# A change to a kernel

A Trainium2 kernel in raw Bass. Each change is traced through the code before it is run; then its result is given, and at the end why.

## The inputs

From the reference program:

~~~python
kernel_name = 'mk_recurrent_d1_jaxref_r4_9e49bf'
~~~

The reference program's inputs, by name, type and shape:

~~~text
L0_attn_hidden_states: float32 [4, 512, 512]
L0_attn_slope_rate: float32 [16, 1, 1]
L0_attn_w_qkv: float32 [6144, 512]
L0_attn_w_gate: float32 [2048, 512]
L0_attn_w_out: float32 [512, 2048]
L0_attn_norm_w: float32 [2048]
L0_ffn_router_weight: float32 [64, 512]
L0_ffn_router_bias: float32 [64]
L0_ffn_expert_bias: float32 [64, 512]
~~~

## The kernel

This version passes the check below. Parts that the changes do not touch are left out, as marked.

~~~python
from contextlib import ExitStack
import numpy as np
import concourse.bass as bass
from concourse import mybir
ALU = mybir.AluOpType
ACT = mybir.ActivationFunctionType
F32 = mybir.dt.float32
F32R = mybir.dt.float32r
AX = mybir.AxisListType.X
P = 128
B, N, H = 4, 512, 512
NH, HD = 16, 128
KT = H // P
PAIRS = NH // 2
E = 64
TOP = 8
NX = 6
TAKEN = -3e38
LN_EPS = 1e-5
RMS_EPS = 1e-6
QK0, VV, QK1, GG, OO = range(5)
QK = (QK0, QK1)
CW = (512, 384, 256, 128)
CP = (0, 512, 896, 1152)
CS = (0, 512, 1024, 1280)
class Lane:
    def __init__(self, sem):
        self.sem, self.count, self.queue, self.known = sem, 0, [], {}
    def wait_list(self, after):
        need = {}
        for ev in after:
# ... lines 32 to 43 left out
        return [(lane.sem, v) for lane, v in need.items()]
    def do(self, make, *after, mark=True):
        self.queue.append((self.wait_list([a for a in after if a]), make, (self.sem, 1) if mark else None))
        if not mark:
            return None
        self.count += 1
        known = dict(self.known)
        known[self] = self.count
        return (self, self.count, known)
    def dma(self, port, out, in_, *after):
        def make(eng):
            return eng.dma_start(out, in_)
        self.queue.append((self.wait_list([a for a in after if a]), make, (port.sem, 16)))
        port.count += 16
        known = dict(self.known)
        known[port] = port.count
        return (port, port.count, known)
# ... lines 61 to 70 left out
class Ring:
    def __init__(self, n):
        self.free = [(i, ()) for i in range(n)]
    def take(self):
        return self.free.pop(0)
    def give(self, i, *evs):
        self.free.append((i, evs))
def build(nc, x, w, slope, norm_w, rw, rb, eb, ident_in, steps_in, out):
    gscr = nc.dram_tensor("gscr", (B * N, H), F32, kind="Internal").ap()
    dscr = nc.dram_tensor("dscr", (NH, P + N), F32, kind="Internal").ap()
    dtab = nc.dram_tensor("dtab", (NH, P, N), F32, kind="Internal").ap()
    with ExitStack() as ctx:
        def sb(name, shape, dt=F32):
            return ctx.enter_context(nc.sbuf_tensor(name, shape, dt))
        def sem(name):
            return ctx.enter_context(nc.semaphore(name))
        xh, xl = sb("xh", [P, 3, KT, N], F32R), sb("xl", [P, 3, KT, N], F32R)
        wh, wl = sb("wh", [P, 5, 1024], F32R), sb("wl", [P, 5, 1024], F32R)
        vh, vl = sb("vh", [P, 6, 256], F32R), sb("vl", [P, 6, 256], F32R)
        qh, ql = sb("qh", [P, N], F32R), sb("ql", [P, N], F32R)
        kh, kl = sb("kh", [P, N], F32R), sb("kl", [P, N], F32R)
        ph, pl = sb("ph", [P, 1280], F32R), sb("pl", [P, 1280], F32R)
        zh, zl = sb("zh", [P, 2, N], F32R), sb("zl", [P, 2, N], F32R)
        rh, rl = sb("rh", [P, KT, E], F32R), sb("rl", [P, KT, E], F32R)
        eh, el = sb("eh", [P, H], F32R), sb("el", [P, H], F32R)
        whl, wT = sb("whl", [P, 2 * E], F32R), sb("wT", [P, P], F32R)
        raw = sb("raw", [P, 2, 1024])
        T = sb("T", [P, 4, N])
        D = sb("D", [P, 2, 2, N])
        sg = sb("sg", [P, 2, N])
        yacc = sb("yacc", [P, 2, 4, H])
        ss = sb("ss", [P, 2, N])
        sq = sb("sq", [P, 2, N])
        xs = sb("xs", [P, NX, H])
        lg = sb("lg", [P, 4, E])
        ex = sb("ex", [P, 4, E])
        en = sb("en", [P, 4, E])
        rest = sb("rest", [P, E])
        wt = sb("wt", [P, E])
        ident = sb("ident", [P, P])
        ebase = sb("ebase", [P, E])
        mhalf = sb("mhalf", [P, 4])
        ones = sb("ones", [P, 1])
        dexp = sb("dexp", [P, E])
        dval = sb("dval", [P, E])
        dzero = sb("dzero", [NH, P])
        sl = sb("sl", [P, 1])
        nw = sb("nw", [P, NH])
        rbias = sb("rbias", [E, 1])
        st = sb("st", [P, 4, 6])
        mv = sb("mv", [P, 16, 2])
        ve = sb("ve", [P, 16])
        rstd = sb("rstd", [P, 16])
        mx = sb("mx", [P, 4])
        top = sb("top", [P, TOP])
        es = sb("es", [P, 4])
# ... lines 127 to 129 left out
        ro = sb("ro", [P, 2, 4])
        psR = ctx.enter_context(nc.psum_tensor("psR", [P, 4, 512], F32))
        psS = ctx.enter_context(nc.psum_tensor("psS", [P, 1536], F32))
        psO = ctx.enter_context(nc.psum_tensor("psO", [P, 512], F32))
        pe, act, dve, pool = (Lane(sem(n)) for n in ("pe_done", "act_done", "dve_done", "pool_done"))
        sp = Lane(None)
        xs_port = [Port(sem(f"xs{i}")) for i in range(NX)]
        raw_port = [Port(sem(f"raw{i}")) for i in range(2)]
        d_port = [Port(sem(f"d{i}")) for i in range(2)]
        y_port = [[Port(sem(f"y{i}_{t}")) for t in range(4)] for i in range(2)]
        dscr_port = Port(sem("dscr_w"))
        def once(name, dst, src, *after):
            return sp.dma(Port(sem(name)), dst, src, *after)
        ring = Ring(4)
        tring = Ring(4)
        xring = Ring(NX)
        rring = Ring(2)
        sqring = Ring(2)
        def f32(ap):
            return ap.bitcast(F32)
        def mm(o, l, r, start, stop):
            return lambda e: e.matmul(o, l, r, start=start, stop=stop)
        def group(o, ops, after):
            for i, (l, r) in enumerate(ops):
                ev = pe.do(mm(o, l, r, i == 0, i == len(ops) - 1), *(after if i == 0 else ()),
                           mark=i == len(ops) - 1)
            return ev
        ln_ev = {}
        def load_x(tt):
            i, free = xring.take()
            return i, sp.dma(xs_port[i], xs[:, i, :], x[tt * P:(tt + 1) * P, :], *free)
        def stat(tt, i, ld):
            e = dve.do(lambda v: v.bn_stats(st[:, tt % 4, :], xs[:, i, :]), ld)
            e = dve.do(lambda v: v.bn_aggr(mv[:, tt, :], st[:, tt % 4, :]), e)
            e = dve.do(lambda v: v.tensor_scalar(ve[:, tt:tt + 1], mv[:, tt, 1:2], LN_EPS, None, ALU.add), e)
            ln_ev[tt] = pool.do(lambda g: g.tensor_tensor(rstd[:, tt:tt + 1], ve[:, tt:tt + 1], mhalf[:, 0:1],
                                                          ALU.pow), e, mhalf_ev)
        def normalise(tt, i, ld):
            return dve.do(lambda v: v.tensor_scalar(xs[:, i, :], xs[:, i, :], mv[:, tt, 0:1], rstd[:, tt:tt + 1],
                                                    ALU.subtract, ALU.mult), ld, ln_ev[tt])
        x_ready, x_used = {}, {}
        def xpose(tt, i, nx, slot, prev_use=None):
            t = tt % 4
            bank, free = ring.take()
            for k in range(KT):
                ev = pe.do(lambda e, k=k: e.transpose(psR[:, bank, k * P:(k + 1) * P], xs[:, i, k * P:(k + 1) * P],
                                                      ident[:, :]), *((nx, ident_ev) + free if k == 0 else ()),
                           mark=k == KT - 1)
            xring.give(i, ev)
            src = psR[:, bank, :].rearrange("p (k t) -> p k t", k=KT)
            dh, dl = xh[:, slot, :, t * P:(t + 1) * P], xl[:, slot, :, t * P:(t + 1) * P]
            hi = act.do(lambda a: a.activation(dh, src, ACT.Copy), ev, prev_use)
            lo = dve.do(lambda v: v.tensor_sub(dl, src, f32(dh)), hi)
            ring.give(bank, lo)
            x_ready[slot] = lo
        seq = list(range(PAIRS)) + list(range(PAIRS - 2, -1, -1))
        to_load = [(0, p) for p in (QK0, VV, GG, QK1, OO)]
        to_load += [(wi, p) for wi in range(1, len(seq)) for p in (VV, QK0, GG, QK1, OO)]
        w_ready, w_used, loaded = {}, {}, {}
        def load_piece():
            if to_load:
                wi, piece = to_load.pop(0)
                i, free = rring.take()
                loaded[(wi, piece)] = i, sp.dma(raw_port[i], raw[:, i, :], w[seq[wi], piece], *free)
        def split_piece(wi, piece):
            i, ld = loaded.pop((wi, piece))
            def half(a, b):
                hi = act.do(lambda e: e.activation(wh[:, piece, a:b], raw[:, i, a:b], ACT.Copy),
                            ld, w_used.get(piece))
                return dve.do(lambda e: e.tensor_sub(wl[:, piece, a:b], raw[:, i, a:b], f32(wh[:, piece, a:b])), hi)
            half(0, 512)
            lo = half(512, 1024)
            w_ready[piece] = lo
            rring.give(i, lo)
            load_piece()
        d_ready, d_used = {}, {}
        dtab_ev = {}
        def shift_decay(p0, p1):
            src = bass.AP(tensor=dscr.tensor, offset=2 * p0 * (P + N) + P,
                          ap=[[P + N, 2 * (p1 - p0)], [-1, P], [1, N]])
            ev = once(f"dtab{p0}", dtab[2 * p0:2 * p1], src, *dscr_ev)
            for p in range(p0, p1):
                dtab_ev[p] = ev
        def load_decay(wi):
            p = seq[wi]
            d_ready[wi] = sp.dma(d_port[wi % 2], D[:, wi % 2, :, :],
                                 dtab[2 * p:2 * p + 2].rearrange("h j t -> j h t"), d_used.get(wi - 2), dtab_ev[p])
        def project(slot, piece, off):
            bank, free = ring.take()
            ws = [slice(off + k * P, off + (k + 1) * P) for k in range(KT)]
            ops = [(wh[:, piece, ws[k]], xh[:, slot, k, :]) for k in range(KT)]
            ops += [(wh[:, piece, ws[k]], xl[:, slot, k, :]) for k in range(KT)]
            ops += [(wl[:, piece, ws[k]], xh[:, slot, k, :]) for k in range(KT)]
            ev = group(psR[:, bank, :], ops, (x_ready[slot], w_ready[piece]) + free)
            w_used[piece] = x_used[slot] = ev
            return bank, ev
        owed = []
        def settle():
            while owed:
                owed.pop(0)()
        def silu(bank, ev, hi_ap, lo_ap, done):
            t, free = tring.take()
            e = act.do(lambda a: a.activation(T[:, t, :], psR[:, bank, :], ACT.Sigmoid), ev, *free)
            e = dve.do(lambda v: v.tensor_mul(T[:, t, :], psR[:, bank, :], T[:, t, :]), e)
            ring.give(bank, e)
            settle()
            def split():
                hi = act.do(lambda a: a.activation(hi_ap, T[:, t, :], ACT.Copy), e)
                ready[done] = lo = dve.do(lambda v: v.tensor_sub(lo_ap, T[:, t, :], f32(hi_ap)), hi)
                tring.give(t, lo)
            owed.append(split)
        ready = {}
        def vslot(s, t):
            return (s % 2) * 2 + t if t < 2 else 2 + t
        def values(s, t0, slot):
            bank, free = ring.take()
            for j in range(2):
                tk = slice((t0 + j) * P, (t0 + j + 1) * P)
                wv = [slice(k * 256, k * 256 + 256) for k in range(KT)]
                ops = [(xh[:, slot, k, tk], wh[:, VV, wv[k]]) for k in range(KT)]
                ops += [(xh[:, slot, k, tk], wl[:, VV, wv[k]]) for k in range(KT)]
                ops += [(xl[:, slot, k, tk], wh[:, VV, wv[k]]) for k in range(KT)]
                ev = group(psR[:, bank, j * 256:j * 256 + 256], ops,
                           (x_ready[slot], w_ready[VV]) + free if j == 0 else ())
            w_used[VV] = x_used[slot] = ev
            i = vslot(s, t0)
            silu(bank, ev, vh[:, i:i + 2, :].rearrange("p t n -> p (t n)"),
                 vl[:, i:i + 2, :].rearrange("p t n -> p (t n)"), ("v", s, t0 // 2))
        s_free = [None]
        def scores(qk_ready):
            evs = []
            for c in range(4):
                ks, o = slice(c * P, (c + 1) * P), psS[:, CS[c]:CS[c] + CW[c]]
                ops = [(kh[:, ks], qh[:, c * P:]), (kh[:, ks], ql[:, c * P:]), (kl[:, ks], qh[:, c * P:])]
                evs.append(group(o, ops, (qk_ready, s_free[0]) if c == 0 else ()))
            return [evs[0], evs[1], evs[3], evs[3]]
        def decayed(evs, wi, hh):
            done, pend = [None] * 4, None
            def finish(c, t, e):
                o = slice(CP[c], CP[c] + CW[c])
                e = act.do(lambda a: a.activation(ph[:, o], T[:, t, :CW[c]], ACT.Copy), e)
                e = dve.do(lambda v: v.tensor_sub(pl[:, o], T[:, t, :CW[c]], f32(ph[:, o])), e)
                tring.give(t, e)
                done[c] = e
            def decay(c, t, free):
                return dve.do(lambda v: v.tensor_mul(T[:, t, :CW[c]], psS[:, CS[c]:CS[c] + CW[c]],
                                                     D[:, wi % 2, hh, :CW[c]]), evs[c], d_ready[wi], *free)
            for c in range(4):
                t, free = tring.take()
                e = decay(c, t, free)
                settle()
                if pend:
                    finish(*pend)
                pend = (c, t, e)
            s_free[0] = d_used[wi] = e
            finish(*pend)
            return done
        o_free, sg_free, ss_ev = [()], {}, {}
# ... lines 288 to 297 left out
        def gated(u, s, hh, head, ev, sig, first):
            t, free = tring.take()
            z = dve.do(lambda v: v.scalar_tensor_tensor(T[:, t, :], psO[:, :], nw[:, head:head + 1],
                                                        sg[:, u % 2, :], ALU.mult, ALU.mult),
                       ev, sig, nw_ev, *free)
            sg_free[u] = z
            settle()
            j, qfree = sqring.take()
            q = act.do(lambda a: a.activation(sq[:, j, :], psO[:, :], ACT.Square), z, *qfree)
            o_free[0] = (z, q)
            def split():
                hi = act.do(lambda a: a.activation(zh[:, hh, :], T[:, t, :], ACT.Copy), z)
                ready["z"] = lo = dve.do(lambda v: v.tensor_sub(zl[:, hh, :], T[:, t, :], f32(zh[:, hh, :])), hi)
                tring.give(t, lo)
            owed.append(split)
            y = s % 2
            if first:
                a = pool.do(lambda g: g.tensor_copy(ss[:, y, :], sq[:, j, :]), q, ss_ev.get(y))
# ... lines 316 to 318 left out
            sqring.give(j, a)
        def gate(u, slot, hh):
            bank, ev = project(slot, GG, hh * 512)
            e = act.do(lambda a: a.activation(sg[:, u % 2, :], psR[:, bank, :], ACT.Sigmoid), ev, sg_free.get(u - 2))
            ring.give(bank, e)
            return e
        y_ev = {}
        def rms(y):
            for t in range(4):
                ev = pe.do(mm(psO[:, t:t + 1], ss[:, y, t * P:(t + 1) * P], ones[:, :], True, True),
                           *((ss_ev[y], ones_ev) + o_free[0] if t == 0 else ()), mark=t == 3)
            ss_ev[y] = ev
            e = dve.do(lambda v: v.tensor_scalar(vo[:, y, :], psO[:, 0:4], 1.0 / (NH * HD), RMS_EPS,
                                                 ALU.mult, ALU.add), ev)
            o_free[0] = (e,)
            rms_ev[y] = pool.do(lambda g: g.tensor_tensor(ro[:, y, :], vo[:, y, :], mhalf[:, :], ALU.pow),
                                e, mhalf_ev)
        rms_ev, held = {}, {}
        def out_tile(bank, t, heads, after):
            tk = slice(t * P, (t + 1) * P)
            for hh in heads:
                wo = slice(hh * 512, hh * 512 + 512)
                ops = [(zh[:, hh, tk], wh[:, OO, wo]), (zh[:, hh, tk], wl[:, OO, wo]), (zl[:, hh, tk], wh[:, OO, wo])]
                for j, (l, r) in enumerate(ops):
                    ev = pe.do(mm(psR[:, bank, :], l, r, hh == 0 and j == 0, hh == 1 and j == 2),
                               *(after if hh == heads[0] and j == 0 else ()), mark=j == 2)
            w_used[OO] = ev
            return ev
        def add_tile(y, t, bank, ev, first):
            acc = yacc[:, y, t, :]
            if first:
                e = dve.do(lambda v: v.tensor_copy(acc, psR[:, bank, :]), ev, y_ev.get((y, t)))
            else:
                e = dve.do(lambda v: v.tensor_add(acc, psR[:, bank, :], acc), ev, y_ev.get((y, t)))
            ring.give(bank, e)
            y_ev[(y, t)] = e
        def project_out(y, first):
            for t in range(4):
                bank, free = ring.take()
                ev = out_tile(bank, t, (0, 1), (ready["z"], w_ready[OO]) + free)
                add_tile(y, t, bank, ev, first)
        def fetch(tt, late=False):
            rows = slice(tt * P, (tt + 1) * P)
            if late:
                i, free = rring.take()
                ld = sp.dma(raw_port[i], raw[:, i, 0:512], x[rows, :], *free)
                ld = sp.dma(raw_port[i], raw[:, i, 512:1024], gscr[rows, :], g_ev[tt], *free)
                held[tt] = raw[:, i, 0:512], raw[:, i, 512:1024], (ld,), lambda e: rring.give(i, e)
            else:
                i, ldx = load_x(tt)
                j, free = xring.take()
                ldg = sp.dma(xs_port[j], xs[:, j, :], gscr[rows, :], g_ev[tt], *free)
                def give(e):
                    xring.give(i, e)
                    xring.give(j, e)
                held[tt] = xs[:, i, :], xs[:, j, :], (ldx, ldg), give
        def finish_tile(y, tt):
            t = tt % 4
            acc = yacc[:, y, t, :]
            xt, gt, landed, give = held.pop(tt)
            e = dve.do(lambda v: v.scalar_tensor_tensor(acc, acc, ro[:, y, t:t + 1], gt, ALU.mult, ALU.mult),
                       y_ev[(y, t)], rms_ev[y], *landed)
            e = dve.do(lambda v: v.tensor_add(acc, acc, xt), e)
            give(e)
            y_ev[(y, t)] = sp.dma(y_port[y][t], out[tt * P:(tt + 1) * P, :], acc, e)
        lg_ev, ex_ev, g_ev, rt = {}, {}, {}, {}
        def router_logits(b, slot):
            bank, free = ring.take()
            ops = [(rh[:, k, :], xh[:, slot, k, :]) for k in range(KT)]
            ops += [(rh[:, k, :], xl[:, slot, k, :]) for k in range(KT)]
            ops += [(rl[:, k, :], xh[:, slot, k, :]) for k in range(KT)]
            ev = group(psR[:E, bank, :], ops, (x_ready[slot], r_ready) + free)
            x_used[slot] = ev
            t, tfree = xring.take()
            e = act.do(lambda a: a.activation(xs[:E, t, :], psR[:E, bank, :], ACT.Identity, bias=rbias[:, :]),
                       ev, rbias_ev, *tfree)
            ring.give(bank, e)
            rt["logits"] = t, e
        def router_shift(b):
            t, e = rt["logits"]
            bank2, free = ring.take()
            for k in range(4):
                ev = pe.do(lambda p, k=k: p.transpose(psR[:, bank2, k * E:(k + 1) * E], xs[:E, t, k * P:(k + 1) * P],
                                                      ident[:E, :E]), *((e,) + free if k == 0 else ()), mark=k == 3)
            xring.give(t, ev)
            src = psR[:, bank2, 0:4 * E].rearrange("p (t e) -> p t e", t=4)
            e = dve.do(lambda v: v.tensor_reduce(mx[:, :], src, AX, ALU.max), ev, rt.get("mx"))
            for k in range(4):
                e2 = dve.do(lambda v, k=k: v.tensor_scalar(lg[:, k, :], psR[:, bank2, k * E:(k + 1) * E],
                                                           mx[:, k:k + 1], None, ALU.subtract),
                            e, rt.get("top_done"))
            rt["mx"] = e2
            ring.give(bank2, e2)
            lg_ev[b] = e2
        def router_exp(b):
            prev = rt.get("top_done")
            e1 = act.do(lambda a: a.activation(ex[:, :, :], lg[:, :, :], ACT.Sigmoid), lg_ev[b], prev)
            e2 = act.do(lambda a: a.activation(en[:, :, :], lg[:, :, :], ACT.Sigmoid, scale=-1.0), lg_ev[b], prev)
            e = dve.do(lambda v: v.reciprocal(en[:, :, :], en[:, :, :]), e2)
            ex_ev[b] = e = dve.do(lambda v: v.tensor_mul(ex[:, :, :], ex[:, :, :], en[:, :, :]), e, e1)
            e = dve.do(lambda v: v.tensor_reduce(es[:, :], ex[:, :, :], AX, ALU.add), e, prev)
            rt["sums"] = dve.do(lambda v: v.reciprocal(ra[:, 4 * b:4 * b + 4, 1], es[:, :]), e)
        def router_top(tt):
            b, k = divmod(tt, 4)
# ... lines 423 to 432 left out
        def router_turn(tt):
# ... lines 434 to 438 left out
            rt["wT"] = e
        def router_out(tt, i, ld):
            bank, free = ring.take()
            ev = group(psR[:, bank, :], [(wT[:, :], eh[:, :]), (wT[:, :], el[:, :])], (rt["wT"], e_ready) + free)
# ... lines 443 to 454 left out
        mhalf_ev = pool.do(lambda g: g.memset(mhalf[:, :], -0.5))
        ebase_ev = pool.do(lambda g: g.memset(ebase[:, :], float(np.e)))
        ones_ev = pool.do(lambda g: g.memset(ones[:, :], 1.0))
        z_ev = pool.do(lambda g: g.memset(dzero[:, :], 0.0))
        act.do(lambda a: a.activation(T[:, 0, 0:1], ones[:, :], ACT.Sigmoid), ones_ev)
        first_x = [load_x(t) for t in range(4)]
        ident_ev = once("ident_in", ident[:, :], ident_in)
        load_piece()
        sl_ev = once("slope_in", sl[:, :], bass.AP(tensor=slope.tensor, offset=0, ap=[[1, NH], [0, 8], [1, 1]]))
        dexp_ev = once("steps_in", dexp[:, :], steps_in)
        load_piece()
        nw_ev = once("nw_in", nw[:, :], norm_w)
        rbias_ev = once("rb_in", rbias[:, :], rb)
        second_x = [load_x(4 + t) for t in range(2)]
        for t in range(4):
            stat(t, *first_x[t])
        normal = [normalise(t, *first_x[t]) for t in range(4)]
        split_piece(0, QK0)
        for t in range(4):
            xpose(t, first_x[t][0], normal[t], 0)
        second_x += [load_x(6 + t) for t in range(2)]
        e = pool.do(lambda g: g.tensor_scalar(dexp[:, :], dexp[:, :], sl[:, :], None, ALU.mult), sl_ev, dexp_ev)
        def decay_powers(c0, c1):
            for i in range(c0, c1, 8):
                ev = pool.do(lambda g, i=i: g.tensor_tensor(dval[:, i:i + 8], ebase[:, i:i + 8], dexp[:, i:i + 8],
                                                            ALU.pow), e, ebase_ev)
            return ev
        decay_powers(0, 40)
        split_piece(0, VV)
        for t in range(4):
            stat(4 + t, *second_x[t])
        normal = [normalise(4 + t, *second_x[t]) for t in range(4)]
        dscr_ev = (
            sp.dma(dscr_port, bass.AP(tensor=dscr.tensor, offset=0, ap=[[P + N, NH], [1, P]]), dzero[:, :], z_ev),
            sp.dma(dscr_port, bass.AP(tensor=dscr.tensor, offset=P, ap=[[P + N, NH], [E, 8], [1, E]]), dval[:, :],
                   decay_powers(40, E)),
        )
        shift_decay(0, 1)
        load_decay(0)
        split_piece(0, GG)
        order = [(p, b) for p in range(PAIRS) for b in (0, 1)]
        order += [(p, b) for p in range(PAIRS - 1, -1, -1) for b in (2, 3)]
        S = len(order)
        wi_of = [s // 2 if s < 16 else (s - 2) // 2 for s in range(S)]
        xslot = {0: 0, 1: 1, 2: 2, 3: 0}
        pend = {}
        def later(u, fn):
            pend.setdefault(u, []).append(fn)
        def prep_tile(tt, u, slot):
            later(u - 2.5, lambda: held.__setitem__(tt, load_x(tt)))
            later(u - 2, lambda: stat(tt, *held[tt]))
            later(u - 1, lambda: held.__setitem__(tt, (held[tt][0], normalise(tt, *held[tt]))))
            later(u, lambda: xpose(tt, *held[tt], slot, x_used.get(slot)))
        def router(b, u):
            slot = xslot[b]
            later(u, lambda: router_logits(b, slot))
            later(u + 1, lambda: router_shift(b))
            later(u + 2, lambda: router_exp(b))
            for t in range(4):
                tt, v = b * 4 + t, u + 3 + 2 * t
                later(v, lambda tt=tt: router_top(tt))
                later(v + 0.5, lambda tt=tt: held.__setitem__(tt, load_x(tt)))
                later(v + 1.2, lambda tt=tt: router_turn(tt))
                later(v + 1, lambda tt=tt: router_out(tt, *held[tt]))
        router(0, 4)
        router(1, 14)
        for t in range(4):
            prep_tile(8 + t, 19 + 2 * t, 2)
            prep_tile(12 + t, (30, 30, 31, 32)[t], 0)
        def finish(u, tt, after, late=False):
            later(u + 0.5, lambda: fetch(tt, late))
            if after:
                later(after, lambda: finish_tile(tt // 4 % 2, tt))
        for t in range(4):
            finish(30 + t // 2, t, 31 + t // 2)
            finish(32 + t // 2, 4 + t, 33 + t // 2)
            finish(61 + t // 2, 8 + t, (62.9, 63)[t // 2], t > 1)
            finish(62 if t == 0 else 63, 12 + t, None, t == 3)
        router(2, 34)
        router(3, 44)
        def load_router():
            i, free = xring.take()
            held["r"] = i, sp.dma(xs_port[i], xs[:, i, 0:KT * E], rw, *free)
            j, free = xring.take()
            ld = sp.dma(xs_port[j], xs[0:E, j, :], eb, *free)
            held["e"] = j, sp.dma(xs_port[j], xs[E:P, j, :], eb, ld)
        def split_router():
            nonlocal r_ready, e_ready
            i, ld = held.pop("r")
            src = xs[:, i, 0:KT * E].rearrange("p (k e) -> p k e", k=KT)
            hi = act.do(lambda a: a.activation(rh[:, :, :], src, ACT.Copy), ld)
            r_ready = dve.do(lambda v: v.tensor_sub(rl[:, :, :], src, f32(rh[:, :, :])), hi)
            xring.give(i, r_ready)
            j, ld = held.pop("e")
            hi = act.do(lambda a: a.activation(eh[:, :], xs[:, j, :], ACT.Copy), ld)
            e_ready = dve.do(lambda v: v.tensor_sub(el[:, :], xs[:, j, :], f32(eh[:, :])), hi)
            xring.give(j, e_ready)
        r_ready = e_ready = None
        later(1.5, load_router)
        later(3, split_router)
        def hook(u):
            for fn in pend.pop(u, ()):
                fn()
        p_ready = None
        sig = {}
        def finish_head(u):
            s, hh = divmod(u, 2)
            p, b = order[s]
            ev = mix(s, hh, p_ready)
            gated(u, s, hh, 2 * p + hh, ev, sig[u], p == (0 if s < 16 else PAIRS - 1) and hh == 0)
        for s in range(S):
# ... lines 566 to 569 left out
            for hh in range(2):
                u = 2 * s + hh
                hook(u - 0.1)
                bank, ev = project(slot, QK[hh], 0)
                silu(bank, ev, kh[:, :], kl[:, :], "k")
                bank, ev = project(slot, QK[hh], 512)
                silu(bank, ev, qh[:, :], ql[:, :], "q")
                if u > 0:
                    finish_head(u - 1)
                if new_pair and hh == 0:
                    split_piece(wi, GG)
                if last_of_pair and hh == 1:
                    split_piece(wi + 1, QK0)
                hook(u + 0.2)
                if s == 0 and hh == 0:
                    values(0, 0, slot)
                    values(0, 2, slot)
                elif hh == 0:
                    values(s, 2, slot)
                elif s + 1 < S:
                    values(s + 1, 0, xslot[order[s + 1][1]])
                if s == 0 and hh == 0:
                    for t in range(4):
                        xpose(4 + t, second_x[t][0], normal[t], 1)
                    split_piece(0, QK1)
                if u == 2 * S - 1:
                    sig[u] = gate(u, slot, hh)
                evs = scores(ready["q"])
                p_ready = decayed(evs, wi, hh)
                if u < 2 * S - 1:
                    sig[u] = gate(u, slot, hh)
                if new_pair:
                    split_piece(wi, (QK1, OO)[hh])
                if s == 0 and hh == 0:
                    split_piece(0, OO)
                    shift_decay(1, PAIRS)
                if s == 0 and hh == 0 or new_pair and hh == 1:
                    if wi + 1 < len(seq):
                        load_decay(wi + 1)
# ... lines 609 to 618 left out
        settle()
        tiles = [ring.take() for t in range(4)]
        for t, (bank, free) in enumerate(tiles):
            out_tile(bank, t, (0,), (ready["z"], w_ready[OO]) + free)
        finish_head(2 * S - 1)
        settle()
        evs = []
        for t, (bank, _) in enumerate(tiles):
            evs.append(out_tile(bank, t, (1,), (ready["z"],)))
            if t == 1:
                rms(y)
        for t in range(4):
            add_tile(y, t, tiles[t][0], evs[t], False)
        for t in range(4):
            finish_tile(y, b * 4 + t)
        assert not pend
        ends = [y_ev[(y, t)] for y in range(2) for t in range(4)]
        with nc.Block() as block:
            @block.tensor
# ... lines 638 to 655 left out
def kernel(L0_attn_hidden_states, L0_attn_slope_rate, L0_attn_w_qkv, L0_attn_w_gate, L0_attn_w_out, L0_attn_norm_w,
# ... lines 657 to 665 left out
    for i, piece in enumerate(QK):
# ... lines 667 to 671 left out
    arrays = {
# ... lines 673 to 680 left out
        "steps_in": -np.tile(np.arange(N, dtype=np.float32).reshape(8, E), (NH, 1)),
    }
    nc = _bacc.Bacc("TRN2", target_bir_lowering=False, num_devices=1)
    args = {n: nc.dram_tensor(n, a.shape, mybir.dt.from_np(a.dtype), kind="ExternalInput").ap()
            for n, a in arrays.items()}
    out = nc.dram_tensor("out_0_dram", (B * N, H), F32, kind="ExternalOutput").ap()
# ... lines 687 to 690 left out
~~~

## The check

Each version is built for the chip and then run in the instruction-level simulator with its race detector on. The run must end, and the outputs must be finite and agree with the reference within bounds. A version can fail by a data race, a semaphore race, a deadlock, NaN or inf, wrong values, a read of memory that it has not written, or a refusal by the build. The simulator fills memory that was never written with NaN and refuses most reads of bytes that still belong to an earlier tile. The race detector takes semaphore waits and drains, with what follows from them, as order. Queue order serves between TensorE's matmuls and transposes, except in the row-tile case below; on another engine it does not order a compute instruction's write after an earlier compute instruction's read, whatever the distance. It also counts as data races, when nothing orders them, two engines on one PSUM bank and 32-partition quadrant, reads included; two matmuls from different row tiles of one tiling mode into one bank and quadrant; and two Pool instructions in which different Q7 cores both read or both write the same 16 partitions, the cores being counted from each operand's start partition. A wait on an engine's compute instruction covers its earlier compute instructions. Most reads of SBUF or PSUM bytes last written under another tensor's name are refused, padding included.

## Change 1, to the kernel above

~~~diff
--- before.py
+++ after.py
@@ -16,6 +16,7 @@
 TOP = 8
 NX = 6
 TAKEN = -3e38
+WARM = 3
 LN_EPS = 1e-5
 RMS_EPS = 1e-6
 QK0, VV, QK1, GG, OO = range(5)
@@ -91,7 +92,7 @@
         kh, kl = sb("kh", [P, N], F32R), sb("kl", [P, N], F32R)
         ph, pl = sb("ph", [P, 1280], F32R), sb("pl", [P, 1280], F32R)
         zh, zl = sb("zh", [P, 2, N], F32R), sb("zl", [P, 2, N], F32R)
-        rh, rl = sb("rh", [P, KT, E], F32R), sb("rl", [P, KT, E], F32R)
+        rhl = sb("rhl", [P, KT, 2 * E], F32R)
         eh, el = sb("eh", [P, H], F32R), sb("el", [P, H], F32R)
         whl, wT = sb("whl", [P, 2 * E], F32R), sb("wT", [P, P], F32R)
         raw = sb("raw", [P, 2, 1024])
@@ -116,7 +117,7 @@
         dzero = sb("dzero", [NH, P])
         sl = sb("sl", [P, 1])
         nw = sb("nw", [P, NH])
-        rbias = sb("rbias", [E, 1])
+        rbias = sb("rbias", [P, 1])
         st = sb("st", [P, 4, 6])
         mv = sb("mv", [P, 16, 2])
         ve = sb("ve", [P, 16])
@@ -149,59 +150,73 @@
             return ap.bitcast(F32)
         def mm(o, l, r, start, stop):
             return lambda e: e.matmul(o, l, r, start=start, stop=stop)
-        def group(o, ops, after):
+        def group(o, ops, after, then={}):
             for i, (l, r) in enumerate(ops):
-                ev = pe.do(mm(o, l, r, i == 0, i == len(ops) - 1), *(after if i == 0 else ()),
+                ev = pe.do(mm(o, l, r, i == 0, i == len(ops) - 1), *(after if i == 0 else ()), *then.get(i, ()),
                            mark=i == len(ops) - 1)
             return ev
         ln_ev = {}
         def load_x(tt):
             i, free = xring.take()
             return i, sp.dma(xs_port[i], xs[:, i, :], x[tt * P:(tt + 1) * P, :], *free)
-        def stat(tt, i, ld):
-            e = dve.do(lambda v: v.bn_stats(st[:, tt % 4, :], xs[:, i, :]), ld)
+        def moments(tt, i, ld):
+            return dve.do(lambda v: v.bn_stats(st[:, tt % 4, :], xs[:, i, :]), ld)
+        def spread(tt, e):
             e = dve.do(lambda v: v.bn_aggr(mv[:, tt, :], st[:, tt % 4, :]), e)
             e = dve.do(lambda v: v.tensor_scalar(ve[:, tt:tt + 1], mv[:, tt, 1:2], LN_EPS, None, ALU.add), e)
             ln_ev[tt] = pool.do(lambda g: g.tensor_tensor(rstd[:, tt:tt + 1], ve[:, tt:tt + 1], mhalf[:, 0:1],
                                                           ALU.pow), e, mhalf_ev)
+        def stat(tt, i, ld):
+            spread(tt, moments(tt, i, ld))
         def normalise(tt, i, ld):
             return dve.do(lambda v: v.tensor_scalar(xs[:, i, :], xs[:, i, :], mv[:, tt, 0:1], rstd[:, tt:tt + 1],
                                                     ALU.subtract, ALU.mult), ld, ln_ev[tt])
-        x_ready, x_used = {}, {}
-        def xpose(tt, i, nx, slot, prev_use=None):
-            t = tt % 4
-            bank, free = ring.take()
+        x_ready, x_hi, x_used = {}, {}, {}
+        def turn(i, nx, in_psO=False):
+            bank, free = (None, o_free[0]) if in_psO else ring.take()
+            dst = psO if in_psO else psR[:, bank, :]
             for k in range(KT):
-                ev = pe.do(lambda e, k=k: e.transpose(psR[:, bank, k * P:(k + 1) * P], xs[:, i, k * P:(k + 1) * P],
+                ev = pe.do(lambda e, k=k: e.transpose(dst[:, k * P:(k + 1) * P], xs[:, i, k * P:(k + 1) * P],
                                                       ident[:, :]), *((nx, ident_ev) + free if k == 0 else ()),
                            mark=k == KT - 1)
             xring.give(i, ev)
-            src = psR[:, bank, :].rearrange("p (k t) -> p k t", k=KT)
+            return bank, ev
+        def place(tt, bank, ev, slot, prev_use=None):
+            t = tt % 4
+            src = (psO[:, :] if bank is None else psR[:, bank, :]).rearrange("p (k t) -> p k t", k=KT)
             dh, dl = xh[:, slot, :, t * P:(t + 1) * P], xl[:, slot, :, t * P:(t + 1) * P]
             hi = act.do(lambda a: a.activation(dh, src, ACT.Copy), ev, prev_use)
             lo = dve.do(lambda v: v.tensor_sub(dl, src, f32(dh)), hi)
-            ring.give(bank, lo)
-            x_ready[slot] = lo
+            if bank is None:
+                o_free[0] = (lo,)
+            else:
+                ring.give(bank, lo)
+            x_ready[slot] = x_ready[(slot, t)] = lo
+            x_hi[(slot, t)] = hi
+        def xpose(tt, i, nx, slot, prev_use=None):
+            place(tt, *turn(i, nx), slot, prev_use)
         seq = list(range(PAIRS)) + list(range(PAIRS - 2, -1, -1))
-        to_load = [(0, p) for p in (QK0, VV, GG, QK1, OO)]
+        to_load = [(0, p) for p in (VV, QK0, GG, QK1, OO)]
         to_load += [(wi, p) for wi in range(1, len(seq)) for p in (VV, QK0, GG, QK1, OO)]
-        w_ready, w_used, loaded = {}, {}, {}
+        w_ready, w_hi, w_used, loaded = {}, {}, {}, {}
         def load_piece():
             if to_load:
                 wi, piece = to_load.pop(0)
                 i, free = rring.take()
                 loaded[(wi, piece)] = i, sp.dma(raw_port[i], raw[:, i, :], w[seq[wi], piece], *free)
+        def split_half(wi, piece, c):
+            i, ld = loaded[(wi, piece)]
+            cs = slice(c * 512, c * 512 + 512)
+            w_hi[(piece, c)] = hi = act.do(lambda e: e.activation(wh[:, piece, cs], raw[:, i, cs], ACT.Copy),
+                                           ld, w_used.get(piece))
+            w_ready[(piece, c)] = lo = dve.do(
+                lambda e: e.tensor_sub(wl[:, piece, cs], raw[:, i, cs], f32(wh[:, piece, cs])), hi)
+            if c == 1:
+                rring.give(i, lo)
+                load_piece()
         def split_piece(wi, piece):
-            i, ld = loaded.pop((wi, piece))
-            def half(a, b):
-                hi = act.do(lambda e: e.activation(wh[:, piece, a:b], raw[:, i, a:b], ACT.Copy),
-                            ld, w_used.get(piece))
-                return dve.do(lambda e: e.tensor_sub(wl[:, piece, a:b], raw[:, i, a:b], f32(wh[:, piece, a:b])), hi)
-            half(0, 512)
-            lo = half(512, 1024)
-            w_ready[piece] = lo
-            rring.give(i, lo)
-            load_piece()
+            split_half(wi, piece, 0)
+            split_half(wi, piece, 1)
         d_ready, d_used = {}, {}
         dtab_ev = {}
         def shift_decay(p0, p1):
@@ -220,7 +235,7 @@
             ops = [(wh[:, piece, ws[k]], xh[:, slot, k, :]) for k in range(KT)]
             ops += [(wh[:, piece, ws[k]], xl[:, slot, k, :]) for k in range(KT)]
             ops += [(wl[:, piece, ws[k]], xh[:, slot, k, :]) for k in range(KT)]
-            ev = group(psR[:, bank, :], ops, (x_ready[slot], w_ready[piece]) + free)
+            ev = group(psR[:, bank, :], ops, (x_ready[slot], w_ready[(piece, off // 512)]) + free)
             w_used[piece] = x_used[slot] = ev
             return bank, ev
         owed = []
@@ -249,8 +264,12 @@
                 ops = [(xh[:, slot, k, tk], wh[:, VV, wv[k]]) for k in range(KT)]
                 ops += [(xh[:, slot, k, tk], wl[:, VV, wv[k]]) for k in range(KT)]
                 ops += [(xl[:, slot, k, tk], wh[:, VV, wv[k]]) for k in range(KT)]
-                ev = group(psR[:, bank, j * 256:j * 256 + 256], ops,
-                           (x_ready[slot], w_ready[VV]) + free if j == 0 else ())
+                if s == 0 and t0 == j == 0:
+                    then = {0: (x_hi[(slot, 0)], w_hi[(VV, 0)]), 2: (w_hi[(VV, 1)],),
+                            4: (w_ready[(VV, 1)],), 8: (x_ready[(slot, 0)],)}
+                else:
+                    then = {0: (x_ready[(slot, t0 + j)], w_ready[(VV, 1)])}
+                ev = group(psR[:, bank, j * 256:j * 256 + 256], ops, free if j == 0 else (), then)
             w_used[VV] = x_used[slot] = ev
             i = vslot(s, t0)
             silu(bank, ev, vh[:, i:i + 2, :].rearrange("p t n -> p (t n)"),
@@ -301,15 +320,18 @@
                                                         sg[:, u % 2, :], ALU.mult, ALU.mult),
                        ev, sig, nw_ev, *free)
             sg_free[u] = z
-            settle()
-            j, qfree = sqring.take()
-            q = act.do(lambda a: a.activation(sq[:, j, :], psO[:, :], ACT.Square), z, *qfree)
-            o_free[0] = (z, q)
             def split():
                 hi = act.do(lambda a: a.activation(zh[:, hh, :], T[:, t, :], ACT.Copy), z)
                 ready["z"] = lo = dve.do(lambda v: v.tensor_sub(zl[:, hh, :], T[:, t, :], f32(zh[:, hh, :])), hi)
                 tring.give(t, lo)
-            owed.append(split)
+            settle()
+            if u == 2 * S - 1:
+                split()
+            else:
+                owed.append(split)
+            j, qfree = sqring.take()
+            q = act.do(lambda a: a.activation(sq[:, j, :], psO[:, :], ACT.Square), z, *qfree)
+            o_free[0] = (z, q)
             y = s % 2
             if first:
                 a = pool.do(lambda g: g.tensor_copy(ss[:, y, :], sq[:, j, :]), q, ss_ev.get(y))
@@ -355,11 +377,16 @@
         def project_out(y, first):
             for t in range(4):
                 bank, free = ring.take()
-                ev = out_tile(bank, t, (0, 1), (ready["z"], w_ready[OO]) + free)
+                ev = out_tile(bank, t, (0, 1), (ready["z"], w_ready[(OO, 1)]) + free)
                 add_tile(y, t, bank, ev, first)
-        def fetch(tt, late=False):
+        def fetch(tt, where=xs):
             rows = slice(tt * P, (tt + 1) * P)
-            if late:
+            if where is D:
+                i, used = len(seq) % 2, d_used[len(seq) - 2]
+                sp.dma(d_port[i], D[:, i, 0, :], x[rows, :], used)
+                ld = sp.dma(d_port[i], D[:, i, 1, :], gscr[rows, :], g_ev[tt], used)
+                held[tt] = D[:, i, 0, :], D[:, i, 1, :], (ld,), lambda e: None
+            elif where is raw:
                 i, free = rring.take()
                 ld = sp.dma(raw_port[i], raw[:, i, 0:512], x[rows, :], *free)
                 ld = sp.dma(raw_port[i], raw[:, i, 512:1024], gscr[rows, :], g_ev[tt], *free)
@@ -381,41 +408,54 @@
             e = dve.do(lambda v: v.tensor_add(acc, acc, xt), e)
             give(e)
             y_ev[(y, t)] = sp.dma(y_port[y][t], out[tt * P:(tt + 1) * P, :], acc, e)
+        def scale_tile(y, tt, bank, ev):
+            acc = yacc[:, y, tt % 4, :]
+            xt, gt, landed, give = held[tt]
+            e = dve.do(lambda v: v.tensor_mul(acc, psR[:, bank, :], gt), ev, *landed)
+            ring.give(bank, e)
+            y_ev[(y, tt % 4)] = e
+        def finish_scaled_tile(y, tt):
+            t = tt % 4
+            acc = yacc[:, y, t, :]
+            xt, gt, landed, give = held.pop(tt)
+            e = dve.do(lambda v: v.scalar_tensor_tensor(acc, acc, ro[:, y, t:t + 1], xt, ALU.mult, ALU.add),
+                       y_ev[(y, t)], rms_ev[y])
+            y_ev[(y, t)] = sp.dma(y_port[y][t], out[tt * P:(tt + 1) * P, :], acc, e)
         lg_ev, ex_ev, g_ev, rt = {}, {}, {}, {}
         def router_logits(b, slot):
             bank, free = ring.take()
-            ops = [(rh[:, k, :], xh[:, slot, k, :]) for k in range(KT)]
-            ops += [(rh[:, k, :], xl[:, slot, k, :]) for k in range(KT)]
-            ops += [(rl[:, k, :], xh[:, slot, k, :]) for k in range(KT)]
-            ev = group(psR[:E, bank, :], ops, (x_ready[slot], r_ready) + free)
+            ops = [(rhl[:, k, :], xh[:, slot, k, :]) for k in range(KT)]
+            ops += [(rhl[:, k, :], xl[:, slot, k, :]) for k in range(KT)]
+            ev = group(psR[:, bank, :], ops, (x_ready[slot], r_ready) + free)
             x_used[slot] = ev
             t, tfree = xring.take()
-            e = act.do(lambda a: a.activation(xs[:E, t, :], psR[:E, bank, :], ACT.Identity, bias=rbias[:, :]),
-                       ev, rbias_ev, *tfree)
+            e = act.do(lambda a: a.activation(xs[:, t, :], psR[:, bank, :], ACT.Identity, bias=rbias[:, :]),
+                       ev, rbias_ev, rzero_ev, *tfree)
             ring.give(bank, e)
             rt["logits"] = t, e
         def router_shift(b):
             t, e = rt["logits"]
             bank2, free = ring.take()
             for k in range(4):
-                ev = pe.do(lambda p, k=k: p.transpose(psR[:, bank2, k * E:(k + 1) * E], xs[:E, t, k * P:(k + 1) * P],
-                                                      ident[:E, :E]), *((e,) + free if k == 0 else ()), mark=k == 3)
+                ev = pe.do(lambda p, k=k: p.transpose(psR[:, bank2, k * P:(k + 1) * P], xs[:, t, k * P:(k + 1) * P],
+                                                      ident[:, :]), *((e,) + free if k == 0 else ()), mark=k == 3)
             xring.give(t, ev)
-            src = psR[:, bank2, 0:4 * E].rearrange("p (t e) -> p t e", t=4)
-            e = dve.do(lambda v: v.tensor_reduce(mx[:, :], src, AX, ALU.max), ev, rt.get("mx"))
+            src = psR[:, bank2, :].rearrange("p (t e) -> p t e", t=4)
+            e = act.do(lambda a: a.activation(en[:, :, :], src[:, :, E:2 * E], ACT.Copy), ev, rt.get("en_free"))
+            e = dve.do(lambda v: v.tensor_add(lg[:, :, :], src[:, :, 0:E], en[:, :, :]), e, rt.get("top_done"))
+            ring.give(bank2, e)
+            e = dve.do(lambda v: v.tensor_reduce(mx[:, :], lg[:, :, :], AX, ALU.max), e, rt.get("mx"))
             for k in range(4):
-                e2 = dve.do(lambda v, k=k: v.tensor_scalar(lg[:, k, :], psR[:, bank2, k * E:(k + 1) * E],
-                                                           mx[:, k:k + 1], None, ALU.subtract),
-                            e, rt.get("top_done"))
+                e2 = dve.do(lambda v, k=k: v.tensor_scalar(lg[:, k, :], lg[:, k, :], mx[:, k:k + 1], None,
+                                                           ALU.subtract), e)
             rt["mx"] = e2
-            ring.give(bank2, e2)
             lg_ev[b] = e2
         def router_exp(b):
             prev = rt.get("top_done")
             e1 = act.do(lambda a: a.activation(ex[:, :, :], lg[:, :, :], ACT.Sigmoid), lg_ev[b], prev)
             e2 = act.do(lambda a: a.activation(en[:, :, :], lg[:, :, :], ACT.Sigmoid, scale=-1.0), lg_ev[b], prev)
             e = dve.do(lambda v: v.reciprocal(en[:, :, :], en[:, :, :]), e2)
-            ex_ev[b] = e = dve.do(lambda v: v.tensor_mul(ex[:, :, :], ex[:, :, :], en[:, :, :]), e, e1)
+            ex_ev[b] = rt["en_free"] = e = dve.do(lambda v: v.tensor_mul(ex[:, :, :], ex[:, :, :], en[:, :, :]), e, e1)
             e = dve.do(lambda v: v.tensor_reduce(es[:, :], ex[:, :, :], AX, ALU.add), e, prev)
             rt["sums"] = dve.do(lambda v: v.reciprocal(ra[:, 4 * b:4 * b + 4, 1], es[:, :]), e)
         def router_top(tt):
@@ -455,8 +495,9 @@
         mhalf_ev = pool.do(lambda g: g.memset(mhalf[:, :], -0.5))
         ebase_ev = pool.do(lambda g: g.memset(ebase[:, :], float(np.e)))
         ones_ev = pool.do(lambda g: g.memset(ones[:, :], 1.0))
+        rzero_ev = pool.do(lambda g: g.memset(rbias[E:P, :], 0.0), ones_ev)
         z_ev = pool.do(lambda g: g.memset(dzero[:, :], 0.0))
-        act.do(lambda a: a.activation(T[:, 0, 0:1], ones[:, :], ACT.Sigmoid), ones_ev)
+        act.do(lambda a: a.activation(es[:, 0:1], ones[:, :], ACT.Sigmoid), ones_ev)
         first_x = [load_x(t) for t in range(4)]
         ident_ev = once("ident_in", ident[:, :], ident_in)
         load_piece()
@@ -464,34 +505,44 @@
         dexp_ev = once("steps_in", dexp[:, :], steps_in)
         load_piece()
         nw_ev = once("nw_in", nw[:, :], norm_w)
-        rbias_ev = once("rb_in", rbias[:, :], rb)
+        rbias_ev = once("rb_in", rbias[0:E, :], rb)
         second_x = [load_x(4 + t) for t in range(2)]
+        idle, _ = tring.take()
+        e = dve.do(lambda v: v.memset(T[:, idle, :], 0.0))
+        for i in range(WARM):
+            ev = pe.do(mm(psS[:, 0:512], T[:, idle, 0:P], T[:, idle, :], True, True), e)
+        tring.give(idle, ev)
+        m = [moments(t, *first_x[t]) for t in range(2)]
+        normal, turned = [], []
         for t in range(4):
-            stat(t, *first_x[t])
-        normal = [normalise(t, *first_x[t]) for t in range(4)]
+            spread(t, m[t])
+            if t < 2:
+                m.append(moments(t + 2, *first_x[t + 2]))
+            if t > 0:
+                normal.append(normalise(t - 1, *first_x[t - 1]))
+                turned.append(turn(first_x[t - 1][0], normal[t - 1]))
+        normal.append(normalise(3, *first_x[3]))
+        turned.append(turn(first_x[3][0], normal[3], True))
+        split_half(0, VV, 0)
+        second_x += [load_x(6 + t) for t in range(2)]
+        split_half(0, VV, 1)
+        place(0, *turned[0], 0)
+        place(1, *turned[1], 0)
+        place(2, *turned[2], 0)
+        place(3, *turned[3], 0)
         split_piece(0, QK0)
-        for t in range(4):
-            xpose(t, first_x[t][0], normal[t], 0)
-        second_x += [load_x(6 + t) for t in range(2)]
         e = pool.do(lambda g: g.tensor_scalar(dexp[:, :], dexp[:, :], sl[:, :], None, ALU.mult), sl_ev, dexp_ev)
-        def decay_powers(c0, c1):
-            for i in range(c0, c1, 8):
-                ev = pool.do(lambda g, i=i: g.tensor_tensor(dval[:, i:i + 8], ebase[:, i:i + 8], dexp[:, i:i + 8],
-                                                            ALU.pow), e, ebase_ev)
-            return ev
-        decay_powers(0, 40)
-        split_piece(0, VV)
-        for t in range(4):
+        dval_ev = pool.do(lambda g: g.tensor_tensor(dval[:, :], ebase[:, :], dexp[:, :], ALU.pow), e, ebase_ev)
+        for t in range(2):
             stat(4 + t, *second_x[t])
-        normal = [normalise(4 + t, *second_x[t]) for t in range(4)]
+        split_piece(0, GG)
         dscr_ev = (
             sp.dma(dscr_port, bass.AP(tensor=dscr.tensor, offset=0, ap=[[P + N, NH], [1, P]]), dzero[:, :], z_ev),
             sp.dma(dscr_port, bass.AP(tensor=dscr.tensor, offset=P, ap=[[P + N, NH], [E, 8], [1, E]]), dval[:, :],
-                   decay_powers(40, E)),
+                   dval_ev),
         )
         shift_decay(0, 1)
         load_decay(0)
-        split_piece(0, GG)
         order = [(p, b) for p in range(PAIRS) for b in (0, 1)]
         order += [(p, b) for p in range(PAIRS - 1, -1, -1) for b in (2, 3)]
         S = len(order)
@@ -521,15 +572,15 @@
         for t in range(4):
             prep_tile(8 + t, 19 + 2 * t, 2)
             prep_tile(12 + t, (30, 30, 31, 32)[t], 0)
-        def finish(u, tt, after, late=False):
-            later(u + 0.5, lambda: fetch(tt, late))
+        def finish(u, tt, after, where=xs):
+            later(u + 0.5, lambda: fetch(tt, where))
             if after:
                 later(after, lambda: finish_tile(tt // 4 % 2, tt))
         for t in range(4):
             finish(30 + t // 2, t, 31 + t // 2)
             finish(32 + t // 2, 4 + t, 33 + t // 2)
-            finish(61 + t // 2, 8 + t, (62.9, 63)[t // 2], t > 1)
-            finish(62 if t == 0 else 63, 12 + t, None, t == 3)
+            finish(61, 8 + t, (62.9, 62.9, 63, None)[t], raw if t == 3 else xs)
+            finish((61, 61, 62.4, 62.4)[t], 12 + t, None, (raw, D, xs, xs)[t])
         router(2, 34)
         router(3, 44)
         def load_router():
@@ -542,8 +593,8 @@
             nonlocal r_ready, e_ready
             i, ld = held.pop("r")
             src = xs[:, i, 0:KT * E].rearrange("p (k e) -> p k e", k=KT)
-            hi = act.do(lambda a: a.activation(rh[:, :, :], src, ACT.Copy), ld)
-            r_ready = dve.do(lambda v: v.tensor_sub(rl[:, :, :], src, f32(rh[:, :, :])), hi)
+            hi = act.do(lambda a: a.activation(rhl[:, :, 0:E], src, ACT.Copy), ld)
+            r_ready = dve.do(lambda v: v.tensor_sub(rhl[:, :, E:2 * E], src, f32(rhl[:, :, 0:E])), hi)
             xring.give(i, r_ready)
             j, ld = held.pop("e")
             hi = act.do(lambda a: a.activation(eh[:, :], xs[:, j, :], ACT.Copy), ld)
@@ -570,38 +621,52 @@
             for hh in range(2):
                 u = 2 * s + hh
                 hook(u - 0.1)
+                if u == 0:
+                    values(0, 0, slot)
+                    values(0, 2, slot)
                 bank, ev = project(slot, QK[hh], 0)
                 silu(bank, ev, kh[:, :], kl[:, :], "k")
+                if u == 0:
+                    stat(6, *second_x[2])
                 bank, ev = project(slot, QK[hh], 512)
                 silu(bank, ev, qh[:, :], ql[:, :], "q")
+                if u == 1:
+                    sig[u] = gate(u, slot, hh)
+                    for t in range(2):
+                        xpose(4 + t, second_x[t][0], normal[t], 1)
                 if u > 0:
                     finish_head(u - 1)
+                if u == 1:
+                    for t in range(2, 4):
+                        xpose(4 + t, second_x[t][0], normal[t], 1)
                 if new_pair and hh == 0:
                     split_piece(wi, GG)
                 if last_of_pair and hh == 1:
                     split_piece(wi + 1, QK0)
                 hook(u + 0.2)
                 if s == 0 and hh == 0:
-                    values(0, 0, slot)
-                    values(0, 2, slot)
+                    settle()
+                    sig[u] = gate(u, slot, hh)
+                    stat(7, *second_x[3])
+                    split_piece(0, QK1)
                 elif hh == 0:
                     values(s, 2, slot)
                 elif s + 1 < S:
                     values(s + 1, 0, xslot[order[s + 1][1]])
-                if s == 0 and hh == 0:
-                    for t in range(4):
-                        xpose(4 + t, second_x[t][0], normal[t], 1)
-                    split_piece(0, QK1)
                 if u == 2 * S - 1:
                     sig[u] = gate(u, slot, hh)
+                    settle()
                 evs = scores(ready["q"])
+                if u == 0:
+                    normal = [normalise(4 + t, *second_x[t]) for t in range(4)]
                 p_ready = decayed(evs, wi, hh)
-                if u < 2 * S - 1:
+                if 1 < u < 2 * S - 1:
                     sig[u] = gate(u, slot, hh)
                 if new_pair:
                     split_piece(wi, (QK1, OO)[hh])
+                if s == 0 and hh == 1:
+                    split_piece(0, OO)
                 if s == 0 and hh == 0:
-                    split_piece(0, OO)
                     shift_decay(1, PAIRS)
                 if s == 0 and hh == 0 or new_pair and hh == 1:
                     if wi + 1 < len(seq):
@@ -619,18 +684,18 @@
         settle()
         tiles = [ring.take() for t in range(4)]
         for t, (bank, free) in enumerate(tiles):
-            out_tile(bank, t, (0,), (ready["z"], w_ready[OO]) + free)
+            out_tile(bank, t, (0,), (ready["z"], w_ready[(OO, 1)]) + free)
         finish_head(2 * S - 1)
-        settle()
-        evs = []
+        finish_tile((S - 2) % 2, order[S - 2][1] * 4 + 3)
         for t, (bank, _) in enumerate(tiles):
-            evs.append(out_tile(bank, t, (1,), (ready["z"],)))
-            if t == 1:
+            pe.do(mm(psR[:, bank, :], ident[:, :], yacc[:, y, t, :], False, False), y_ev[(y, t)], mark=False)
+        for t, (bank, _) in enumerate(tiles):
+            ev = out_tile(bank, t, (1,), (ready["z"],))
+            scale_tile(y, b * 4 + t, bank, ev)
+            if t == 0:
                 rms(y)
         for t in range(4):
-            add_tile(y, t, tiles[t][0], evs[t], False)
-        for t in range(4):
-            finish_tile(y, b * 4 + t)
+            finish_scaled_tile(y, b * 4 + t)
         assert not pend
         ends = [y_ev[(y, t)] for y in range(2) for t in range(4)]
         with nc.Block() as block:
~~~

### Trace

1. Hunks in order.
- `WARM = 3`. `rh`, `rl` merge into `rhl` [P,4,128]. `rbias` grows to [P,1].
- `group` gains per-op waits `then`. `stat` splits into `moments`/`spread`, `xpose` into `turn`/`place`, with `psO` as an optional target.
- The load order starts VV, QK0. `split_half` keys `w_ready`, `w_hi` by (piece, half). `project`, `values`, `project_out` use those keys.
- `gated`: the last head splits `z` before the Square.
- `fetch` can land in `D` or `raw`. New `scale_tile`, `finish_scaled_tile`.
- Router: 128-partition logits, full transposes, `en` holds the low half, `rt["en_free"]`.
- Prologue: `rbias[E:P]` memset, dummy Sigmoid into `es`, warm matmuls into `psS[:, 0:512]`, interleaved statistics, one `dval` pow.
- `finish` times, main-loop order at u=0, 1, 63, tail with an identity matmul of `yacc`.

2. `mix`, `play`, `router_out`, `router_top`, `router_turn`, `wait_list`, part of `gated` and loop lines 566-569, 609-618 are left out; nothing below rests on them.

3. Warm matmuls. `idle` = T slot 0, zeroed by DVE, and each matmul waits on `e`. They write `psS` bank 0, next written by `scores` on TensorE, which the check orders by queue. `tring.give(idle, ev)` puts slot 0 last with the matmul's event, so the fourth `silu` waits on it through `*free`. Both operands are plain F32 in SBUF with N=512.

4. Dummy Sigmoid into `es[:, 0:1]`. The next writer is the DVE `tensor_reduce(es...)` in `router_exp`, waiting on `e`, which follows `e1`, a later ScalarE instruction. A wait on a compute instruction covers earlier compute instructions of that engine, so the two writes are ordered.

5. `rbias`. The memset writes partitions 64-127, the DMA partitions 0-63, and the Identity activation waits on `rbias_ev` and `rzero_ev`. Do two Pool writes clash by core? No other Pool instruction writes `rbias`. The memset also waits on `ones_ev`, covering the three earlier memsets; `dzero` is a different tensor on partitions 0-15.

6. Statistics slots. `st[:, tt % 4]`: moments 0, 1, then 2, 3 fill slots 0-3, each read by `bn_aggr` in `spread`. `stat(4)` rewrites slot 0 waiting only on `ld`. Is the earlier read covered? DVE has already run `spread(0)`'s `tensor_scalar` waiting on that `bn_aggr`, and `spread(1)` likewise. `stat(6)`, `stat(7)` come after the same waits in `spread(2)`, `spread(3)`. All four reads finish before the rewrites.

7. Prologue banks. `turn` 0, 1, 2 take banks 0, 1, 2; tile 3 goes to `psO` with `o_free[0] = ()`, so `(nx, ident_ev) + free` is a valid tuple. In `place`, DVE waits on `hi`, so ScalarE and DVE never share a bank at once. `place(3)` sets `o_free[0] = (lo,)`; `rms` waits on it, and its use in `mix` is not printed. `load_x(6)`, `load_x(7)` take xs 0, 1 behind the transposes' events.

8. Weight ring. VV goes to raw 0, QK0 to raw 1. `split_half(0,VV,1)` frees raw 0 for GG, QK0 frees raw 1 for QK1, GG frees raw 0 for OO, QK1 (u=0) frees raw 1 for (1,VV), OO (u=1) frees raw 0 for (1,QK0). `split_piece(1,QK0)` comes at s=1, after that load. `wh[QK1]` is split at u=0 before its use at u=1, and the first `project_out` cannot come before `finish_head(1)` at u=2.

9. `values(0,0)`, j=0, bank 3. Ops 0-1 read `xh` tile 0 and `wh[VV]` 0:512: `x_hi`, `w_hi[(VV,0)]`. Ops 2-3 read 512:1024: `w_hi[(VV,1)]`. Ops 4-7 read `wl`: `w_ready[(VV,1)]`, the later DVE op. Ops 8-11 read `xl`: `x_ready[(0,0)]`. Every read has its writer. At u=1, `values(1,0,1)` finds keys (1,0), (1,1) from the `xpose` calls above it.

10. u=0 settling. Each `silu` settles the previous split; the added `settle()` defines `ready["q"]` before `scores`. `kl` precedes `ql` on DVE, so `ready["q"]` covers it. At u=63 `values` is skipped, and the `settle()` in `gated` for head 62 has already defined `ready["q"]`. `sig[1]` writes `sg[:,1]` while head 0 reads `sg[:,0]`.

11. Router. Output partitions 0-63 hold rh·(xh+xl), 64-127 hold rl·(xh+xl) plus zero bias; the sum adds only the tiny rl·xl term. After the transposes, columns 0:64 and 64:128 of each 128 block are the halves. ScalarE reads bank2, then DVE waits on it and has a single PSUM input. The `en` write waits on `en_free`, its last reader. The later Sigmoid into `en` waits on `lg_ev`, after the add that read it. `lg` is rewritten behind `top_done` and the ScalarE copy, which covers the earlier Sigmoid reads.

12. Late fetches. At 61.5: tiles 8, 9, 10 take two xs slots each, 6 of 6; router 3's last load (53.5) lies well before. Tiles 11, 12 take raw 0 and 1; the last weight split is at u=59. Tile 13 uses `D[:, 1]` (`len(seq)` = 15), whose last reader is wi=13, awaited by `d_used[13]`; wi=14 reads `D[:, 0]`. Both DMAs raise `d_port[1]`, and only the total +32 is awaited. At 62.9 `pend` order is `finish_tile(8)`, `finish_tile(9)`, `fetch(14)`, `fetch(15)`, so four slots return before four are taken. The key is `62.4 + 0.5` against the hook `63 - 0.1`. 62.4 and 62.9 share a binade, with the same spacing dividing 0.5, so the sum is the double nearest 62.9. The passing code reaches `62.9` through that hook.

13. Tail accumulation. Each bank receives head 0 (start on its first matmul), the identity·`yacc` matmul without start, then head 1. Four tiles use four banks, and `mix` and `rms` write `psO`. The Trainium skill, "PSUM — Partial Sum Buffer", states that a matmul without the first flag adds where bits are set, and head 0 set all 512 columns. The new matmul has two F32 operands inside a group of F32R matmuls; on mixing these the Trainium skill does not say, so this stays an open build risk.

14. `yacc` hazards. `scale_tile` overwrites `acc` waiting on `ev`, the head 1 matmul, which covers the unmarked identity matmul that read it. The identity matmul waits on `y_ev[(y,t)]`. The result is (psum·g)·ro + x, equal to the old acc·ro·g + x. `finish_scaled_tile` waits on the scale, which already awaited `landed`, covering `xt`.

15. Last `gated`. ScalarE copies `zh`, then squares `psO` waiting on `z`; `o_free[0] = (z, q)` still guards `rms`. Head 0's `out_tile` reads `zh[:,0]`, and the split writes `zh[:,1]`.

16. Weighing. SBUF grows by nothing of note, since `rhl` equals `rh` plus `rl`. No traced access lacks an order. The riskiest new access is the DMA of `x` and `gscr` into `D[:, 1]`, closed by `used = d_used[len(seq) - 2]`, followed by the `acc` overwrite, closed by `ev`. The remaining risk lies in the mixed-dtype group and the `psO` wait in `mix`. The forecast is a pass.

Verdict before the run: it passes the check (chance of passing: 66 in 100).

### Result

The version failed with a data race.

~~~text
RaceCondition: Serialization hazard (Pool instruction with Q7 core 0 writing SBUF partitions 64-79 then Pool instruction with Q7 core 4 writing SBUF partitions 64-79): the earlier instruction is Pool instruction #8 and engine Pool is only synchronized with Pool instructions through #7 when the current instruction issues; two Q7 cores both reading, or both writing, the same 16 SBUF partitions at the same time can corrupt data and hang the Pool engine (seen on trn2 hardware). Make the Pool engine wait for the earlier instruction's completion before it issues the current one.
Earlier instruction:
I-12093 :  PL Memset wait:S[pool_done]>=3 out=[dt.float32@rbias_set+64:[[1, 64], [1, 1]]] mode=Const constant=0  update:S[pool_done]++1
Current instruction:
I-12096 :  PL TensorTensor wait:S[dve_done]>=5 out=[dt.float32@rstd_set:[[16, 128], [1, 1]]] in=[dt.float32@ve_set:[[16, 128], [1, 1]], dt.float32@mhalf_set:[[4, 128], [1, 1]]] op=AluOpType.pow  update:S[pool_done]++1
~~~

## Trying a fix

The message pairs Pool #8, the memset of `rbias[E:P, :]`, with the first `rstd` power. Q7 cores are counted from the operand's start partition, so in the memset core 0 writes 64-79; in the 128-partition power core 4 does. The memset waits for `pool_done>=3`, the `ones` event, so Pool is synchronized through #7. The power waits for `dve_done>=5`: warm memset, two `moments`, `bn_aggr`, `ve`. None of these waits for #8, and `mhalf_ev` is older. The added `rzero_ev` line set this off; step 5 looked only for writers of `rbias`, but the hazard goes by partitions. A repair can order the two or align the cores. Starting the memset at partition 0 aligns it with every printed full-height Pool operand; the `rb_in` DMA must then follow it. `dzero` already starts at 0.

~~~diff
--- before.py
+++ after.py
@@ -496,5 +496,5 @@
         ebase_ev = pool.do(lambda g: g.memset(ebase[:, :], float(np.e)))
         ones_ev = pool.do(lambda g: g.memset(ones[:, :], 1.0))
-        rzero_ev = pool.do(lambda g: g.memset(rbias[E:P, :], 0.0), ones_ev)
+        rzero_ev = pool.do(lambda g: g.memset(rbias[:, :], 0.0))
         z_ev = pool.do(lambda g: g.memset(dzero[:, :], 0.0))
         act.do(lambda a: a.activation(es[:, 0:1], ones[:, :], ACT.Sigmoid), ones_ev)
@@ -506,5 +506,5 @@
         load_piece()
         nw_ev = once("nw_in", nw[:, :], norm_w)
-        rbias_ev = once("rb_in", rbias[0:E, :], rb)
+        rbias_ev = once("rb_in", rbias[0:E, :], rb, rzero_ev)
         second_x = [load_x(4 + t) for t in range(2)]
         idle, _ = tring.take()
~~~

With start partition 0, core 4 writes 64-79 in the memset and in the power, so the two-core pair is gone. The memset now overlaps the `rb_in` DMA on partitions 0-63; the DMA waits on `rzero_ev`, which depends on nothing later in SP's queue, so no deadlock arises. Semaphore counts and SBUF stay unchanged. What remains is a later fault hidden by this early stop, in the mixed F32 and F32R group or in left-out lines. A pass is more likely than not. Chance of passing: 77 in 100.

The patched version passed the check.

The run confirms that the core mismatch was the only failure this check found. The patch cures it by giving the same core the same partitions, and keeps all of the change; `rb_in` now waits for Pool. The patched version was not run on a chip. "step 5 looked only for writers of `rbias`" is false: it also considered the three earlier memsets and the partitions of `dzero`.

## Why change 1 failed

The deciding rule comes from the check and the message: it concerns partitions and Q7 cores, counted from each operand's start partition, and not tensors. Before the change every printed Pool operand started at partition 0, so one core served the same partitions in each instruction and needed no wait for this.

The message reports corruption and hangs seen on trn2. The Trainium skill, "GPSIMD Engine Reference", agrees that consecutive Pool instructions do not synchronise the cores.

The trace in hindsight. Step 5 asked the right question and answered a different one: "Do two Pool writes clash by core? No other Pool instruction writes `rbias`." That sentence goes by the tensor, where the rule goes by partitions and cores.

The step also looked forwards no further than `dzero` (partitions 0-15), which is clear; the next Pool instruction after it is the pow into `rstd`, on all 128 partitions. In the printed prologue no Pool instruction is given `rzero_ev`; of the printed instructions only the ScalarE activation in `router_logits` is. Step 16's "No traced access lacks an order" was therefore false.

Two smaller statements were wrong without causing the failure. Step 2's "nothing below rests on them" does not fit steps 7 and 16, which leave the `psO` wait in `mix` open. Step 12's "the last weight split is at u=59" is false: `wi_of` gives 14 only for s=30 and s=31, so the printed splits of that pair's GG, QK1 and OO run at u=60 or later. The mixed-dtype risk of step 13 did not occur: the patched version keeps that matmul and passed.

To carry over. When a change adds a Pool instruction, map cores to partitions from each operand's start partition and compare with the Pool instructions before and after it, whatever tensors they touch. Where another core writes the same 16 partitions in both, or reads the same 16 in both, either order the later instruction after the earlier one's completion, by its own wait, through earlier waits or by an explicit drain, or align the start partitions, as in the patch.
